# A change to a kernel

A Trainium2 kernel in raw Bass. Each change is traced through the code before it is run; then its result is given, and at the end why.

## The inputs

From the reference program:

~~~python
kernel_name = 'mk_gnn_preln_d4_gnn_r8_f8f24a'
~~~

The reference program's inputs, by name, type and shape:

~~~text
x: float32 [6250, 64]
src: int32 [206250]
dst: int32 [206250]
edge_attr_5: float32 [206250, 5]
edge_attr_64: float32 [206250, 64]
edge_weight: float32 [206250]
L0_gnn_W1: float32 [64, 64]
L0_gnn_b1: float32 [64]
L0_gnn_W2: float32 [64, 64]
L0_gnn_b2: float32 [64]
L0_gnn_W3: float32 [64, 64]
L0_gnn_b3: float32 [64]
L1_gnn_W1: float32 [64, 64]
L1_gnn_b1: float32 [64]
L1_gnn_W2: float32 [64, 64]
L1_gnn_b2: float32 [64]
L2_gnn_Wh: float32 [64, 64]
L2_gnn_bh: float32 [64]
L2_gnn_Wm: float32 [64, 64]
L2_gnn_bm: float32 [64]
L2_gnn_We: float32 [192, 64]
L2_gnn_be: float32 [64]
L2_gnn_Wl: float32 [64, 64]
L2_gnn_r1_W1: float32 [64, 64]
L2_gnn_r1_b1: float32 [64]
L2_gnn_r1_W2: float32 [64, 64]
L2_gnn_r1_b2: float32 [64]
L2_gnn_r2_W1: float32 [64, 64]
L2_gnn_r2_b1: float32 [64]
L2_gnn_r2_W2: float32 [64, 64]
L2_gnn_r2_b2: float32 [64]
L2_gnn_r3_W1: float32 [64, 64]
L2_gnn_r3_b1: float32 [64]
L2_gnn_r3_W2: float32 [64, 64]
L2_gnn_r3_b2: float32 [64]
L3_gnn_W_lin: float32 [64, 128]
L3_gnn_b_lin: float32 [128]
L3_gnn_W_edge: float32 [5, 128]
L3_gnn_b_edge: float32 [128]
L3_gnn_att: float32 [1, 2, 128]
L3_gnn_bias: float32 [64]
~~~

## The kernel

This version passes the check below. Parts that the changes do not touch are left out, as marked.

~~~python
from contextlib import ExitStack
import concourse.bass as bass
from concourse import mybir
F32 = mybir.dt.float32
BF16 = mybir.dt.bfloat16
F16 = mybir.dt.float16
I32 = mybir.dt.int32
ALU = mybir.AluOpType
ACT = mybir.ActivationFunctionType
AX = mybir.AxisListType
P = 128
D = 64
# ... lines 13 to 15 left out
NP = NH * P
# ... lines 17 to 20 left out
CE = NB * BC
# ... lines 22 to 25 left out
TT = -(-TMAX // (4 * U)) * 4 * U
# ... lines 27 to 34 left out
OFF = 4
SPLIT = 8
TA = 4 * P
FA, FB = 8, 12
SLICE = P // SPLIT
PARTS3 = 4
SLICE3 = P // PARTS3
LAG = 8
MASK = -1e25
RD = 2
NB5 = 5
HEADS = 2
LN_EPS = 1e-5
SLOPE = 0.2
BIG = 1e30
# ... lines 50 to 55 stand in the diff
KA = D + 1 + NB5
TQ = TT // 4
PAIRS = U // 2
HI_BITS = 6
assert FA < FB and 4 * U * (FB + 1) <= TA < TT and NG % 4 == 0
assert NG % 8 == 0 and NH <= 1 << HI_BITS and PAIRS * HI_BITS <= 24 and TQ <= 512
PW = HEADS * D + 2 * HEADS
TAIL = HEADS * (NB5 + 1)
MS, ND = 256, 512
NBS, NBD = -(-NP // MS), -(-NP // ND)
SD = NBD
NBLK = NBS * SD + SD + 1
BLK = MS // P * ND
PAD_NODE = 6400
W = 8
TRIO = 3 * W
# ... lines 72 to 74 left out
BITS = 32
# ... lines 76 to 82 left out
assert CE % (4 * TRIO) == 0 and N <= PAD_NODE < 1 << 13 and PAD_NODE // P >= NH and PAD_NODE // MS == NBS
assert PUT_LOOPS == 2 * HALF + 1 and 0 <= H_REST < GROUPS
PART = 5
# ... lines 86 to 88 left out
LASTSUB = (NP - FULL * ND) // P
DUOS = FULL // 2
assert LASTSUB == 1 and NH == 2 * NBS - 1
assert NBS == PART * 5 and FULL % 4 == 0 and PARTS % 4 == 0
# ... lines 93 to 99 left out
assert PARTS % SLOTS16 == 0 and MAIN % 2 == 0 and len(ROUNDS) < PART and NBD == 2 * DUOS + 1 and E // (EXACT + 1) < P
TR_L2, TR_MEAN, TR_BACK, TR_ATT, TR_TAIL = 4, 5, 6, 7, 8
EV_PQ, EV_ATT, EV_TAIL = 5, 7, 8
# ... lines 103 to 109 left out
def build(nc, a, out):
    ctx = ExitStack()
    with ctx:
        def sb(name, shape, dt=F32):
            return ctx.enter_context(nc.sbuf_tensor(name, shape, dt))
# ... lines 115 to 121 left out
        q_table = [nc.dram_tensor(f"q_table{k}", (NP, D), F32).ap() for k in range(2)]
        lo_row = nc.dram_tensor("lo_row", (TT, P), BF16).ap()
        h_table = nc.dram_tensor("h_table", (NP, HW), F32).ap()
# ... lines 125 to 127 left out
        ident = sb("ident", [P, P])
# ... lines 129 to 134 left out
        arena = sb("arena", [P, 12 * CE + TT])
        col = lambda n, dt=F32: arena[:, n * CE:(n + 1) * CE].bitcast(dt)
        hi_f = [col(4), col(2)]
        lo_f = [col(5), col(3)]
        key_i = [col(1, I32), col(0, I32)]
        key_a = col(6, I32)
        tmp_i = col(11, I32)
        bit_i = col(10, I32)
        mask = col(8, I32)
        scan = col(9)
        zeros = col(10)
        pos_f = col(11)
        hi_scratch = arena[0:1, 11 * CE:11 * CE + TT]
        tile_ge = arena[:, 9 * CE:9 * CE + TT]
        full_slot = [arena[:, r * PART * BLK:(r + 1) * PART * BLK] for r in range(SLOTS32)]
        half_slot = [arena[:, r * PART * BLK // 2:(r + 1) * PART * BLK // 2].bitcast(F16) for r in (2, 3, 4, 5, 0, 1, 6, 7)]
# ... lines 151 to 157 stand in the diff
        oht = [edge[:, o4 + n * U * P:o4 + (n + 1) * U * P] for n in range(2)]
        o4 += 2 * U * P
        lo_bc = [edge[:, o4 + n * U * P // 2:o4 + (n + 1) * U * P // 2].bitcast(BF16) for n in range(4)]
        assert o4 + 2 * U * P <= 12 * CE + TT - 2 * NP
        acc_a = arena[:, 0:NH * LA]
        aend = NH * LA
        proj = arena[:, aend:aend + NH * PW].rearrange("p (h w) -> p h w", w=PW)
        gat8 = [arena[:, aend + n * U * HW:aend + (n + 1) * U * HW].rearrange("p (u w) -> p u w", u=U) for n in range(8)]
        aend += 8 * U * HW
        assert NH * PW <= 8 * U * HW
        masked = arena[:, aend:aend + 2 * U * P]
        aend += 2 * U * P
        wrow = [arena[:, aend + n * U * LA:aend + (n + 1) * U * LA].rearrange("p (u h w) -> p u h w", u=U, h=HEADS) for n in range(2)]
        aend += 2 * U * LA
        rec_flat = arena[:, aend:aend + 8 * U * 10].rearrange("p (t r) -> p t r", r=10)
        rec8 = [arena[:, aend + n * U * 10:aend + (n + 1) * U * 10].rearrange("p (u r) -> p u r", u=U) for n in range(8)]
        aend += 8 * U * 10
        ai_tab = arena[:, aend:aend + NH * HEADS]
        aend += NH * HEADS
        assert aend <= 12 * CE + TT
# ... lines 178 to 191 left out
        assert TX * RD <= 2 * CE + CE // 2
# ... lines 193 to 216 left out
        h_wide = sb("h_wide", [D, 2 * CH * P])
# ... lines 218 to 230 left out
        hist16 = arena[:, 8 * CE:8 * CE + 512 + U * P].bitcast(BF16)
# ... lines 232 to 240 left out
        halves = lambda t, n: t[n * D:(n + 1) * D]
# ... lines 242 to 259 left out
        assert 2 * ND + P + OHB * P // 2 <= 2 * U * P
# ... lines 261 to 272 left out
        pen10 = h_flat[:, 0:NG * 10]
        pen_sb = h_flat[0:1, 0:NG * 10].rearrange("o (g h a) -> o g h a", h=HEADS, a=5)
        pen_eq = acc_flat[0:1, 0:NG * PAIRS]
        lo_l3 = [gat_flat[:, n * U * P // 2:(n + 1) * U * P // 2].bitcast(BF16) for n in range(4)]
        oht_l3 = [onehot_t[:], pay[:].rearrange("p q u r -> p (q u r)")[:, 0:U * P]]
        tails = h_flat[:, 0:NH * TAIL].rearrange("p (h w) -> p h w", w=TAIL)
        same = [ctx.enter_context(nc.psum_tensor(f"same{n}", [P, W * P], F32)) for n in range(2)]
        bank = [same[n // 2][:, n % 2 * 512:(n % 2 + 1) * 512] for n in range(4)]
        bank += [ctx.enter_context(nc.psum_tensor(f"bank{n}", [P, 512], F32)) for n in range(4, 8)]
        w_conv = [sb(f"w_conv{k}", [2 * D, D]) for k in range(5)]
        b_conv = [sb(f"b_conv{k}", [2 * D, 1]) for k in range(5)]
        CONVS = ["L0_gnn_W1", "L0_gnn_W2", "L0_gnn_W3", "L1_gnn_W1", "L1_gnn_W2"]
        MLPS = ["h", "r1_1", "r1_2", "m", "r2_1", "r2_2", "r3_1", "r3_2"]
        mlp_name = {"h": ("Wh", "bh"), "m": ("Wm", "bm")}
# ... lines 287 to 295 stand in the diff
        o5, o6 = 2 * HEADS * D, (2 + NB5) * HEADS * D
        att_bc = hs_flat[:, 0:o5].rearrange("p (h t d) -> p h t d", h=HEADS, t=2)
        we5_bc = hs_flat[:, o5:o6].rearrange("p (k h d) -> p k h d", k=NB5, h=HEADS)
        be5_bc = hs_flat[:, o6:o6 + HEADS * D].rearrange("p (h d) -> p h d", h=HEADS)
        w5 = sb("w5", [P, HEADS, NB5])
        c0 = sb("c0", [P, HEADS])
        w_tail = sb("w_tail", [2 * NB5 + 2, D])
        bias_bc = sb("bias_bc", [P, D])
        rden = sb("rden", [P, NH, HEADS])
        s_const = sem("s_const")
        s_key = sem("s_key")
        s_x0 = sem("s_x0")
        s_x = sem("s_x")
        s_w = sem("s_w")
# ... lines 310 to 362 left out
        n_cp = sem("n_cp")
# ... lines 364 to 366 left out
        f_mm = sem("f_mm")
        f_act = sem("f_act")
        f_res = sem("f_res")
# ... lines 370 to 400 left out
        t_b = sem("t_b")
        t_bt = sem("t_bt")
        t_cb = sem("t_cb")
        t_abs = sem("t_abs")
        t_rel = sem("t_rel")
        t_m = sem("t_m")
        t_ai = sem("t_ai")
        t_nt = sem("t_nt")
        t_mm = sem("t_mm")
        t_s = sem("t_s")
        t_ex = sem("t_ex")
        t_w = sem("t_w")
        t_oh = sem("t_oh")
        t_out = sem("t_out")
# ... lines 415 to 421 stand in the diff
            eng.wait_ge(s, value)
            eng.sem_inc(s_passed, 1)
        def live(i, n):
            return not isinstance(i, int) or 0 <= i * 8 + n < NG
        def eights(eng, body):
            for n in range(-8, 8):
                body(0, n)
            with loop(eng, 1, NG // 8 - 1, long=eng.engine == nc.vector.engine) as i:
                for n in range(8):
                    body(i, n)
            for n in range(8):
                body(NG // 8 - 1, n)
        def nth(i, n, lag=LAG):
            return i * 8 + (n + 1 + lag)
# ... lines 436 to 441 left out
        def conv_groups(k, duo, part):
            at = (k * DUOS + duo) * PART + part
# ... lines 444 to 446 left out
            return range(upto(at), upto(at + 1))
# ... lines 448 to 451 left out
        def _(sp):
            for key, name in ((1, "src"), (0, "dst")):
# ... lines 454 to 458 left out
            rows_of = [a[name + "_t"] for name in ("src", "dst")]
            def load_rows(i, j, r):
                for b in range(3):
                    at = bass.ds(i * (2 * TRIO * P) + (j * TRIO + b * W) * P, W * P)
                    for n in range(2):
                        sp.dma_start(rows_i[r][b * BITS + n * 16:b * BITS + n * 16 + 13, :],
                                     rows_of[n][:, at].to_broadcast([13, W * P])).then_inc(s_rows[r], 16)
# ... lines 466 to 552 left out
                sp.dma_start(lo_row[0:TA].rearrange("(b t) e -> t b e", t=P), lo_sb[:, 0:TA // P, :]).then_inc(d_lo, 16)
                sp.wait_ge(d_lo, 16)
            def store_other_digits():
                full = TT // P
                sp.wait_ge(a_lot, 4)
                sp.dma_start(lo_row[TA:full * P].rearrange("(b t) e -> t b e", t=P), lo_sb[:, TA // P:full, :]).then_inc(d_lo, 16)
                sp.dma_start(lo_row[full * P:TT], lo_sb[0:TT - full * P, full, :]).then_inc(d_lo, 16)
                sp.wait_ge(d_lo, 48)
            lo_rows = lo_row.rearrange("(g u) e -> g (u e)", u=U)
            def load_edges(k, i, n):
                for q in range(SPLIT):
                    ps = slice(q * SLICE, (q + 1) * SLICE)
                    sp.dma_start(pay4[n][ps], rec[ps, bass.ds(i * (4 * U) + n * U, U), :]).then_inc(l_pay[n], 16)
                for q in range(SPLIT):
                    ps = slice(q * SLICE, (q + 1) * SLICE)
# ... lines 568 to 574 stand in the diff
                    load_edges(k, 0, n)
                def more(first, end):
                    with loop(sp, first, end) as i:
                        for n in range(4):
                            sp.wait_ge(l_msg, i * 4 + (k * NG + n - 3 + OFF))
                            sp.wait_ge(l_oht, i * 4 + (k * NG + n - 3 + OFF))
                            load_edges(k, i, n)
                if k:
                    more(1, NG // 4)
                else:
                    more(1, FB)
                    store_other_digits()
                    more(FB, NG // 4)
            store_table(EV_PQ, q_table[0], acc[:])
            store_first_digits()
            load_all_edges(0)
            store_table(EV_PQ + 1, q_table[1], acc[:])
# ... lines 592 to 595 left out
            def parts_of(load, landed):
                for q in range(PARTS3):
                    load(slice(q * SLICE3, (q + 1) * SLICE3)).then_inc(landed, 16)
            def scores(i, n):
                if n % 2 == 0 and live(i, n + 6):
                    at = (n + 6) % 8
                    hold(sp, t_w, nth(i, n - 1))
                    parts_of(lambda ps: sp.dma_start(rec_flat[ps, at * U:(at + 2) * U, :],
                                                     rec[ps, bass.ds(i * (8 * U) + (n + 6) * U, 2 * U), 0:10]), t_rec[at // 2])
# ... lines 605 to 622 left out
        def _(pool):
            nc.gpsimd.memset(ident[:], 0.0).then_inc(s_const, 1)
# ... lines 625 to 639 left out
            nc.gpsimd.affine_select(out=ident[:], in_=ident[:], compare_op=ALU.not_equal, fill=1.0,
# ... lines 641 to 701 left out
            def gathers(table, rows, landed, n):
                for u in range(U):
                    nc.gpsimd.indirect_dma_start(
                        rows[n][:, u, :], None, table,
# ... lines 706 to 721 left out
                score_rows(0, n)
            with loop(pool, 1, NG // 8) as i:
                for n in range(8):
                    score_rows(i, n)
        @block.scalar
        def _(act):
            def load(dst, src):
                act.dma_start(dst, src).then_inc(s_w, 16)
                loads[0] += 1
            loads = [0]
            row = lambda v: v.rearrange("(o d) -> o d", o=1)
            for k, name in enumerate(CONVS):
                for n in range(2):
                    load(halves(w_conv[k], n), a[name])
# ... lines 736 to 745 stand in the diff
            load(w_ew[D:D + 1, HEADS:HEADS + D], row(a["L2_gnn_be"]))
            load(w_ha[:, 0:HEADS * D], a["L3_gnn_W_lin"])
            load(b_ha[:, 0:HEADS * D], row(a["L3_gnn_b_lin"]).to_broadcast([P, HEADS * D]))
            load(hs_flat[:, 0:o5],
                 a["L3_gnn_att"].rearrange("o h d -> o (h d)").to_broadcast([P, HEADS * 2 * D]))
            load(hs_flat[:, o5:o6],
                 a["L3_gnn_W_edge"].rearrange("(o k) d -> o (k d)", o=1).to_broadcast([P, NB5 * HEADS * D]))
            load(hs_flat[:, o6:o6 + HEADS * D], row(a["L3_gnn_b_edge"]).to_broadcast([P, HEADS * D]))
            for hd in range(HEADS):
                o = hd * (NB5 + 1)
                load(w_tail[o:o + NB5, :], a["L3_gnn_W_edge"][:, hd * D:(hd + 1) * D])
                load(w_tail[o + NB5:o + NB5 + 1, :], row(a["L3_gnn_b_edge"][hd * D:(hd + 1) * D]))
            load(bias_bc[:], row(a["L3_gnn_bias"]).to_broadcast([P, D]))
            assert loads[0] == W_LOADS, loads[0]
# ... lines 760 to 776 left out
            def fill_record(pair, q, more=True):
                cols = bass.ds(pair * (2 * U) + q * U, U)
                act.copy(ring_i[:, q, :], pos_r[:, cols])
                act.copy(pay[:, q, :, 0], key_f0[:, cols])
                act.copy(pay[:, q, :, 1], lo_r[:, cols])
                act.wait_ge(d_attr[q], pair * 48 + 48)
                act.copy(pay[:, q, :, 2:2 + NB5], a5[:, q])
                for b in range(4):
                    act.wait_ge(p_pre, pair * 8 + (q * 4 + b + 1))
                    last = act.copy(pay[:, q, 2 * b:2 * b + 2, S5:RW],
# ... lines 787 to 795 left out
            def low_digits(key, column, number, q):
                act.wait_ge(p_hist, number + 1)
                for u in range(U):
                    last = act.activation(bh_lo[:, q, u, :], iota_lo[:], ACT.Abs, bias=lo_f[key][:, bass.ds(column + u, 1)], scale=-1.0)
                last.then_inc(a_far, 1)
                act.wait_ge(a_far, number + 1)
                act.activation(bh_lo[:, q], bh_lo[:, q], ACT.Relu, bias=1.0, scale=-1.0).then_inc(a_oh, 1)
# ... lines 803 to 818 left out
            def node_copies(tr, ev, dst, rows):
                for c, (_, n) in enumerate(CHUNKS):
                    act.wait_ge(n_tr, NCH * tr + c + 1)
                    if c >= 2:
                        act.wait_ge(n_mm, NCH * ev + c - 1)
                    act.copy(dst[0:rows, c % 2, 0:n * P], bank[c % 2][0:rows, 0:n * P]).then_inc(n_cp, 1)
# ... lines 825 to 847 left out
            def outputs(k):
                fn = ACT.Identity if k in (2, 4) else ACT.Relu
                for n in range(DUOS):
# ... lines 851 to 854 left out
                    cols = out_t[:, n * ND:(n + 1) * ND]
                    act.activation(cols, cols, fn, bias=b_conv[k][:, 0:1]).then_inc(a_out, 1)
                act.wait_ge(e_scaled, (k + 1) * (DUOS + 1))
                act.activation(out_tail, out_tail, fn, bias=b_conv[k][0:D, 0:1]).then_inc(a_out, 1)
            act.wait_ge(v_put, TRIOS)
            for n in range(DUOS):
                act.wait_ge(p_dinv, n + 1)
                act.copy(dinv_t[n], bank[n % 2][:]).then_inc(a_dinv, 1)
            act.wait_ge(p_dinv, DUOS + 1)
            act.copy(dinv_tail, bank[2][0:D, 0:P]).then_inc(a_dinv, 1)
# ... lines 865 to 869 left out
            outputs(3)
            outputs(4)
            root(3)
            act.wait_ge(s_w, 16 * W_LOADS)
            for q in range(2):
                act.wait_ge(d_scat[q], EI * 16 * U)
            act.wait_ge(d_tab[0], 16)
            act.dma_start(tabs[1][:, TA:TT, :], rec_src.rearrange("(p t) r -> p t r", p=P)[:, TA:TT, 0:RD]).then_inc(d_tab[1], 16)
            def digit_rows(b):
                act.wait_ge(p_lot, b + 1)
                if b < 3:
                    act.copy(lo_sb[:, 4 * b:4 * b + 4, :], bank[b][:].rearrange("p (b e) -> p b e", b=4)).then_inc(a_lot, 1)
                else:
                    act.copy(lo_sb[:, 12, :], bank[b][:, 0:P])
# ... lines 884 to 895 stand in the diff
                    act.wait_ge(l_lo[n], i * (16 * SPLIT) + (k * (NG // 4) + 1) * 16 * SPLIT)
                    act.activation(lo_bc[n], lo_bc[n], ACT.Abs, bias=neg_p[:, 0:1]).then_inc(l_abs, 1)
                def onehot_rows(i, n):
                    act.wait_ge(l_abs, i * 4 + (G + n + 1))
                    act.wait_ge(l_mm, i * 4 + (G + n - 1 + OFF))
                    act.activation(oht[n % 2], lo_bc[n], ACT.Relu, bias=1.0, scale=-1.0).then_inc(l_oht, 1)
                def silu(i, n):
                    act.wait_ge(l_z, i * 4 + (G + n + 1 + OFF))
                    act.wait_ge(l_out, i * 4 + (G + n - 1 + OFF))
                    act.activation(msg[n % 2], gat4[n], ACT.Silu).then_inc(l_fn, 1)
                def group(i, n, left=4):
                    if left > 2:
                        distance(i + (n + 2) // 4, (n + 2) % 4)
                    if left > 1:
# ... lines 910 to 927 left out
            layer_act(0, "h", FT[1])
            digit_rows(0)
            propagate_act(0)
            layer_act(1, "r1_1", FT[2])
            layer_act(2, "r1_2", FT[2])
            layer_act(3, "m", FT[1])
            layer_act(4, "r2_1", FT[2])
            layer_act(5, "r2_2", FT[2])
            layer_act(6, "r3_1", FT[2])
            layer_act(7, "r3_2", FT[2])
# ... lines 938 to 940 left out
            def scores(i, n):
# ... lines 942 to 944 left out
                if live(i, n + 3):
                    act.wait_ge(t_bt, nth(i, n + 3))
                    act.wait_ge(d_bst, nth(i, n + 1) * 16)
                    act.copy(b_sb[(n + 1) % 2], bank[(n + 1) % 2][0:2 * U, 0:P]).then_inc(t_cb, 1)
                if live(i, n + 2):
                    his = buckets(act, 1, i, n + 2, 8)
                    for b in range(PAIRS):
                        last = act.copy(nt[(n + 2) % 4][:, 0:2, b + 1], ai_tab[:, bass.ds(his[b] * HEADS, HEADS)])
# ... lines 953 to 955 left out
                    act.activation(oht_l3[n % 2], lo_l3[(n + 2) % 4], ACT.Relu, bias=1.0, scale=-1.0).then_inc(t_rel, 1)
                if live(i, n + 3):
                    done = i * (32 * PARTS3) + ((n + 3) // 4 + 1) * 16 * PARTS3
                    act.wait_ge(t_lo[(n + 3) % 4], done)
                    act.activation(lo_l3[(n + 3) % 4], lo_l3[(n + 3) % 4], ACT.Abs, bias=neg_p[:, 0:1]).then_inc(t_abs, 1)
# ... lines 961 to 963 left out
        def _(pe):
            mm = nc.tensor.matmul
            pe.wait_ge(s_const, 11)
            for key in (1,):
                pe.wait_ge(v_l[2 * key], NH)
                mm(bank[0][:, 0:NH], tri[:], cnt[:], start=True, stop=True)
                mm(bank[1][:, 0:NH], ones[:], cnt[:], start=True, stop=True).then_inc(p_base, 1)
                pe.wait_ge(v_base, 1)
                for j in range(4):
                    last = mm(bank[2 + j][0:1, 0:TQ], not_first[0:NH, :], tile_ge[0:NH, j * TQ:(j + 1) * TQ],
                              start=True, stop=True)
                last.then_inc(p_hi, 1)
            def edge_terms(pair, q):
                pe.wait_ge(d_attr[q], pair * 48 + 48)
                for b in range(4):
                    pe.wait_ge(a_pre, pair * 8 + (q * 4 + b + 1))
                    for j in range(2):
                        at = attr_in[q][:, (2 * b + j) * P:(2 * b + j + 1) * P]
                        last = mm(bank[4 + b % 2][:, j * (RW - S5):(j + 1) * (RW - S5)], at, w_ew[:], start=True, stop=True)
                    last.then_inc(p_pre, 1)
            def hist_group(number, q):
                pe.wait_ge(v_oh, number + 1)
                pe.wait_ge(a_oh, number + 1)
                for u in range(U):
                    last = mm(bank[6][:, 0:NH], bh_lo[:, q, u, :], bh_hi[:, q, u, :], start=False, stop=False)
                last.then_inc(p_hist, 1)
            def hist_begin(key):
                if key:
                    pe.wait_ge(v_hist, key)
# ... lines 993 to 999 stand in the diff
                        pe.wait_ge(v_h, wait_h)
# ... lines 1001 to 1007 stand in the diff
                if chunk:
                    chunk(0)
                for c, (_, n) in enumerate(CHUNKS):
                    if chunk:
                        if c + 1 < NCH:
                            chunk(c + 1)
                        pe.wait_ge(n_cp, NCH * tr + c + 1)
                    if c >= 2:
                        pe.wait_ge(n_ev, NCH * ev + c - 1)
                    for j in range(n):
                        b, o = bank[2 + c % 2], j * width
                        if o + width > 512:
                            b, o = bank[4 + c % 2], 0
                        last = mm(b[:, o:o + width], lhs(c, j), weights(c) if callable(weights) else weights, start=True, stop=True)
                    last.then_inc(n_mm, 1)
            def spread_dinv():
                for c, (c0_, n) in enumerate(CHUNKS):
# ... lines 1025 to 1028 left out
                    for j in range(n):
                        last = mm(halves(b, half)[:, j * P:(j + 1) * P], dinv[:, c0_ + j:c0_ + j + 1].to_broadcast([P, D]), ident[:],
# ... lines 1031 to 1033 left out
            def rank_heavy():
                pe.wait_ge(v_heavy, 1)
                mm(bank[3][:, 0:NH], tri[:], heavy_at[:], start=True, stop=True)
                mm(bank[3][:, D:D + NH], ones[:], heavy_at[:], start=True, stop=True).then_inc(p_hoh, 1)
            def heavy_round(k, r):
# ... lines 1039 to 1041 left out
                for j in range(n):
                    first, end = b0 + j == 0, b0 + j == NH - 1
                    if k == 0:
                        last = mm(bank[0][:, 0:2], heavy_oh[:, j, :], node_ids[:, b0 + j, :], start=first, stop=end)
                    else:
                        mm(bank[0][:, 0:D], heavy_oh[:, j, :], hs_hi[:, b0 + j, :], start=first, stop=end)
                        last = mm(bank[1][:, 0:2 * D], heavy_oh[:, j, :], hs_low[:, b0 + j].rearrange("p q d -> p (q d)"),
# ... lines 1049 to 1060 left out
            def conv(k):
# ... lines 1062 to 1064 left out
                for duo in range(DUOS):
                    sums = [halves(bank[6 + duo % 2], n) for n in range(2)]
# ... lines 1067 to 1069 left out
                    for part in range(PART):
                        g = duo * 2 * PART + part * 2
                        moving = [cells(landed(k, g + n)) for n in range(2)]
                        for piece in range(pieces):
                            if piece == 1 and duo == 0 and part < 2:
                                pe.wait_ge(v_split, (k - 1) * 3 + part + 1)
                            for cell in range(PART):
                                for half in range(2):
                                    m = (part * PART + cell) * 2 + half
                                    if m < NH:
                                        last = [mm(sums[n], stationary(k, piece, m), moving[n][:, cell, half * ND:(half + 1) * ND],
# ... lines 1081 to 1088 left out
                    if k:
                        pe.wait_ge(v_split, k * 3)
                        pe.wait_ge(v_excess, (k - 1) * DUOS + duo + 2)
                        for n in range(2):
                            last[n] = mm(sums[n], hs_heavy[:], excess_in[:, n * ND:(n + 1) * ND], start=False, stop=False)
                    for j in range(ND // P):
                        for n in range(2):
                            last[n] = mm(sums[n][:, j * P:(j + 1) * P], hs[:, (duo * 2 + n) * (ND // P) + j, :], ident[:],
# ... lines 1097 to 1103 left out
                for n, (half, s0, count) in enumerate(TAILS):
                    moving = tail_cells(landed(k, MAIN + n))
                    for piece in range(pieces):
                        for cell in range(count):
                            last = mm(sums, stationary(k, piece, (s0 + cell) * 2 + half), moving[:, cell, :],
# ... lines 1109 to 1111 left out
                if k:
                    mm(sums, hs_heavy[:], excess_tail[:], start=False, stop=False)
                mm(sums, hs[:, NH - 1, :], ident[:], start=False, stop=True).then_inc(e_part, 1)
            def out_chunk(c, j):
                if c == 2 * DUOS:
                    return out_tail
                return halves(out_t, c % 2)[:, c // 2 * ND + j * P:c // 2 * ND + (j + 1) * P]
            def project_out(k):
                for c, (_, n) in enumerate(CHUNKS):
# ... lines 1121 to 1124 left out
                    for j in range(n):
                        last = mm(bank[2 + c % 2][:, j * D:(j + 1) * D], out_chunk(c, j), halves(w_conv[k], c % 2), start=True, stop=True)
                    last.then_inc(n_mm, 1)
            def back(k, tr):
                for c, (_, n) in enumerate(CHUNKS):
                    if c % 2 == 0:
                        pe.wait_ge(a_out, k * (DUOS + 1) + c // 2 + 1)
                    if c >= 2:
                        pe.wait_ge(n_cp, NCH * tr + c - 1)
                    for j in range(n):
                        o = c % 2 * D
                        last = nc.tensor.transpose(bank[c % 2][:, j * D:(j + 1) * D], out_chunk(c, j), ident[o:o + D, o:o + D])
                    last.then_inc(n_tr, 1)
            def same_edges():
                def tile(i, n):
                    trio, t = n // TRIO, n % W
                    rows = bits[trio % 2][n % TRIO // W * BITS:(n % TRIO // W + 1) * BITS]
# ... lines 1142 to 1144 left out
                    for half in range(2):
                        mm(bank[2 * (n % 2) + half], rows[:, t * P:(t + 1) * P], rows[:, half * 512:(half + 1) * 512],
                           start=True, stop=half != t // 4)
                    mm(same[n % 2][:, t * P:(t + 1) * P], ident16[:], later16[:], start=False, stop=True).then_inc(p_same, 1)
# ... lines 1149 to 1176 left out
            pe.wait_ge(s_w, 16 * W_LOADS)
            for k in range(5):
                if k in (0, 3):
                    tr = 0 if k == 0 else 2
                    project(k, lambda c, j: hT[:, c % 2, j * P:(j + 1) * P], w_conv[k][0:D, :], D,
                            tr=tr, chunk=transposes(tr, 1 if k == 0 else 2))
# ... lines 1183 to 1186 left out
                    with loop(pe, HALF // 2, HALF) as i:
                        two_stretches(i, GROUPS + H_REST - HALF * H_LOOP)
                    hist_end(1)
                    stretch(2 * HALF, None)
                    pe.wait_ge(v_same, CE + 2)
                    rank_heavy()
                    spread_dinv()
                conv(k)
                if k in (2, 4):
                    back(k, 1 if k == 2 else 3)
            def digit_rows(b):
                for j in range(4):
                    m = min(P, TT - (4 * b + j) * P)
                    if m > 0:
# ... lines 1201 to 1216 stand in the diff
                    word = i * 4 + n
                    his = buckets(pe, 1, i, n, 4)
                    pe.wait_ge(l_oht, word + (G + 1 + OFF))
                    pe.wait_ge(l_z, word + (G - 1 + OFF))
                    for u in range(U):
                        last = mm(bank[4 + n % 2][:, u * D:(u + 1) * D], oht[n % 2][:, u * P:(u + 1) * P],
                                  hs_flat[:, bass.ds(his[u // 2] * D, D)], start=True, stop=True)
                    last.then_inc(l_mm, 1)
                def sums(i, n):
                    word = i * 4 + n
                    pe.wait_ge(l_oh, word + (G + 1))
                    pe.wait_ge(l_msg, word + (G + 1 + OFF))
                    pe.wait_ge(l_add, i * (4 * PAIRS) + (n + G - 1 + OFF) * PAIRS)
                    for u in range(U):
                        last = mm(bank[6 + n % 2][:, u // 2 * D:(u // 2 + 1) * D], onehot[:, n % 2, u, :],
# ... lines 1232 to 1235 left out
                    with loop(pe, first, end) as i:
                        for n in range(4):
                            look_up(i + (n + 1) // 4, (n + 1) % 4)
                            sums(i, n)
                if k:
                    groups(0, NG // 4 - 1)
                else:
                    groups(0, FA)
                    pe.wait_ge(d_tab[1], 16)
                    for b in range(1, 4):
                        digit_rows(b)
                    groups(FA, NG // 4 - 1)
                for n in range(4):
                    if n < 3:
# ... lines 1250 to 1280 stand in the diff
            project(EV_ATT, lambda c, j: hT[:, c % 2, j * P:(j + 1) * P], w_ha[:], PW,
                    tr=TR_ATT, chunk=transposes(TR_ATT, 5))
            def scores(i, n):
                if live(i, n + 3):
                    pe.wait_ge(t_b, nth(i, n + 3))
                    pe.wait_ge(t_cb, nth(i, n + 1))
                    nc.tensor.transpose(bank[(n + 1) % 2][0:2 * U, 0:P], b_e[(n + 3) % 4], ident[:]).then_inc(t_bt, 1)
                if live(i, n + 1):
                    pe.wait_ge(t_nt, nth(i, n + 1))
                    pe.wait_ge(t_rel, nth(i, n + 1))
                    pe.wait_ge(t_s, nth(i, n - 1))
                    for u in range(U):
                        last = mm(bank[6 + (n + 1) % 2][:, u * 4:(u + 1) * 4], oht_l3[(n + 1) % 2][:, u * P:(u + 1) * P],
                                  nt[(n + 1) % 4][:, :, u // 2 + 1], start=True, stop=True)
                    last.then_inc(t_mm, 1)
                if live(i, n):
# ... lines 1297 to 1299 left out
                    for u in range(U):
                        o = u // 2 % 2 * LA
                        last = mm(bank[2 + 2 * (n % 2) + u // 4][:, o:o + LA], onehot[:, n % 2, u, :],
# ... lines 1303 to 1305 left out
            project(EV_TAIL, lambda c, j: tail_t[:, c % 2, j * P:(j + 1) * P], w_tail[:], D,
                    tr=TR_TAIL, chunk=transposes(TR_TAIL, 6, src=tails, width=TAIL))
        @block.vector
        def _(dve):
            v = nc.vector
            do = Chain(dve, v_ch)
            def wide(ap, width):
                return ap.unsqueeze(2).to_broadcast([P, ap.shape[1], width])
# ... lines 1314 to 1328 left out
            do(v.tensor_tensor(not_first[:], ones[:, 0:1], ident[:, 0:1], ALU.subtract))
            do(v.tensor_copy(ident16[:], ident[:]))
# ... lines 1331 to 1348 left out
            src, dst = key_i[1], key_i[0]
            do(v.tensor_scalar(key_a, src, 8, None, ALU.logical_shift_right))
            do(v.tensor_scalar(bit_i, dst, 9, None, ALU.logical_shift_right))
            do(v.scalar_tensor_tensor(key_a, key_a, float(SD), bit_i, ALU.mult, ALU.add))
            do(v.tensor_scalar(key_a, key_a, 17, None, ALU.logical_shift_left))
            for part, keep_bits, shift in ((src, P - 1, 10), (src, P, 2), (dst, ND - 1, 0)):
                do(v.tensor_scalar(bit_i, part, keep_bits, shift, ALU.bitwise_and, ALU.logical_shift_left))
                do(v.tensor_tensor(key_a, key_a, bit_i, ALU.bitwise_or))
            def rank(key):
# ... lines 1358 to 1373 left out
                do(v.tensor_tensor(diag[0:NH, :], first_tile[0:NH, :], ident[0:NH, 0:NH], ALU.mult))
# ... lines 1375 to 1410 left out
            def hist_group(key, column, number, q):
                dve.wait_ge(p_hist, number + 1)
                cols = bass.ds(column, U)
                v.tensor_tensor(bh_hi[:, q], iota_hi[:].unsqueeze(1).to_broadcast([P, U, NH]),
                                wide(hi_f[key][:, cols], NH), ALU.is_equal).then_inc(v_oh, 1)
# ... lines 1416 to 1486 left out
            dve.wait_ge(s_w, 16 * W_LOADS)
            for part in range(2):
                o = HEADS * D + (1 - part) * HEADS
                for rows, tile in ((D, w_ha), (P, b_ha)):
                    both = acc_flat[0:rows, 0:HEADS * D].rearrange("p (h d) -> p h d", h=HEADS)
                    do(v.tensor_tensor(both, tile[:, 0:HEADS * D].rearrange("p (h d) -> p h d", h=HEADS),
                                       att_bc[0:rows, :, part, :], ALU.mult))
# ... lines 1494 to 1574 left out
            for k in range(5):
                for c, (c0_, n) in enumerate(CHUNKS):
                    dve.wait_ge(n_mm, NCH * k + c + 1)
                    v.tensor_tensor(hs[:, c0_:c0_ + n, :],
                                    bank[2 + c % 2][:, 0:n * D].rearrange("p (h d) -> p h d", d=D),
                                    wide(dinv[:, c0_:c0_ + n], D), ALU.mult).then_inc(n_ev, 1)
# ... lines 1581 to 1612 left out
                if k in (2, 4):
                    for c, (c0_, n) in enumerate(CHUNKS):
                        dve.wait_ge(n_tr, NCH * (1 if k == 2 else 3) + c + 1)
                        xs = x[:, c0_:c0_ + n, :]
                        v.tensor_tensor(xs, xs, bank[c % 2][:, 0:n * D].rearrange("p (h d) -> p h d", d=D), ALU.add)\
                            .then_inc(n_cp, 1)
                    dve.wait_ge(n_cp, NCH * (2 if k == 2 else 4))
# ... lines 1620 to 1624 left out
            def propagate(k):
                if k:
                    dve.wait_ge(d_table, 16)
                for c, (c0_, n) in enumerate(CHUNKS):
                    dve.wait_ge(n_mm, NCH * (EV_PQ + k) + c + 1)
                    pq = bank[2 + c % 2][:, 0:n * 2 * D].rearrange("p (h d) -> p h d", d=2 * D)
                    do(v.tensor_copy(hs[:, c0_:c0_ + n, :], pq[:, :, 0:D]))
                    v.tensor_copy(acc[:, c0_:c0_ + n, :], pq[:, :, D:2 * D]).then_inc(n_ev, 1)
                if k == 1:
                    for c, (c0_, n) in enumerate(CHUNKS):
                        dve.wait_ge(n_tr, NCH * TR_BACK + c + 1)
                        xs = x[:, c0_:c0_ + n, :]
                        v.tensor_tensor(xs, xs, bank[c % 2][:, 0:n * D].rearrange("p (h d) -> p h d", d=D), ALU.add)\
                            .then_inc(n_cp, 1)
# ... lines 1639 to 1684 left out
                edge_part(0, 0)
                for n in range(4):
                    group(0, n, first=n == 0)
                def groups(first, end):
                    with loop(dve, first, end) as i:
                        for n in range(4):
                            group(i, n)
                if k:
                    groups(1, NG // 4 - 1)
                else:
                    groups(1, FB)
                    dve.wait_ge(d_tab[1], 16)
                    groups(FB, NG // 4 - 1)
                for n in range(4):
# ... lines 1699 to 1714 stand in the diff
            residual(7, 3, FT[2])
            propagate(1)
            do(v.tensor_tensor(acc[:], acc[:], wide(mean_w[:], D), ALU.mult))
            dve.wait_ge(n_cp, NCH * (TR_BACK + 1))
            do(v.tensor_tensor(x[:], x[:], acc[:], ALU.add))
            norm_relu(3)
            for c, (c0_, n) in enumerate(CHUNKS):
                dve.wait_ge(n_mm, NCH * EV_ATT + c + 1)
                m = min(n, 3)
                last = v.tensor_tensor(proj[:, c0_:c0_ + m, :],
                                       bank[2 + c % 2][:, 0:m * PW].rearrange("p (h d) -> p h d", d=PW),
                                       b_ha[:].unsqueeze(1).to_broadcast([P, m, PW]), ALU.add)
                if n > 3:
                    do(last)
                    last = v.tensor_tensor(proj[:, c0_ + 3, :], bank[4 + c % 2][:, 0:PW], b_ha[:], ALU.add)
# ... lines 1730 to 1760 left out
            def mask_scores(i, n):
                dve.wait_ge(t_bb[n % 2], i * (64 * PARTS3) + (n // 2 + 1) * 16 * PARTS3)
                dve.wait_ge(t_abs, nth(i, n))
                for b in range(PAIRS):
                    e = slice(b * 2 * P, (b + 1) * 2 * P)
# ... lines 1766 to 1792 left out
            def weighted(i, n):
# ... lines 1794 to 1796 left out
                for u0 in (0, U // 2):
                    us = slice(u0, u0 + U // 2)
# ... lines 1799 to 1894 left out
            for c, (c0_, n) in enumerate(CHUNKS):
                dve.wait_ge(n_mm, NCH * EV_TAIL + c + 1)
                xs = x[:, c0_:c0_ + n, :]
# ... lines 1898 to 1901 left out
def kernel(**inputs):
# ... lines 1903 to 1907 left out
    for name, value in inputs.items():
        v = np.ascontiguousarray(value)
        if name == "edge_weight":
            continue
        if name in ("src", "dst"):
# ... lines 1913 to 1915 left out
            aps[name + "_t"] = nc.dram_tensor("in_" + name + "_t", t.shape, mybir.dt.from_np(t.dtype), kind="ExternalInput").ap()
        elif name in ("edge_attr_5", "edge_attr_64"):
            v = np.concatenate([v, np.zeros((EP - E, v.shape[1]), v.dtype)])
            if name == "edge_attr_5":
                t = np.ascontiguousarray(v.reshape(P, CE, NB5).transpose(2, 1, 0)).reshape(NB5, CE * P)
                arrays["in_edge_attr_5t"] = t
                aps["edge_attr_5t"] = nc.dram_tensor("in_edge_attr_5t", t.shape, mybir.dt.from_np(t.dtype), kind="ExternalInput").ap()
# ... lines 1923 to 1925 left out
        aps[name] = nc.dram_tensor("in_" + name, v.shape, mybir.dt.from_np(v.dtype), kind="ExternalInput").ap()
# ... lines 1927 to 1929 left out
~~~

## The check

Each version is built for the chip and then run in the instruction-level simulator with its race detector on. The run must end, and the outputs must be finite and agree with the reference within bounds. A version can fail by a data race, a semaphore race, a deadlock, NaN or inf, wrong values, a read of memory that it has not written, or a refusal by the build. The simulator fills memory that was never written with NaN and refuses most reads of bytes that still belong to an earlier tile.

## Change 1, to the kernel above

~~~diff
--- before.py
+++ after.py
@@ -50,6 +50,7 @@
 CH = 4
 CHUNKS = [(c, min(CH, NH - c)) for c in range(0, NH, CH)]
 NCH = len(CHUNKS)
+UNITS = -(-NCH // 2)
 LH = D + NB5 + 1
 LA = HEADS * LH
 HW = HEADS * D + HEADS
@@ -151,7 +152,8 @@
         staged = half_slot[6:8]
         cells = lambda slot: slot.rearrange("p (c x) -> p c x", c=PART)
         tail_cells = lambda slot: slot[:, 0:13 * P].rearrange("p (c x) -> p c x", c=13)
-        FT = [arena[0:D, n * NP:(n + 1) * NP] for n in range(3)]
+        FT = [arena[:, n * UNITS * CH * P:(n + 1) * UNITS * CH * P] for n in range(3)]
+        assert 3 * UNITS * CH * P <= 2 * NP
         edge = arena[:, 2 * NP:12 * CE + TT]
         pay4 = [edge[:, n * U * RW:(n + 1) * U * RW].rearrange("p (u r) -> p u r", u=U) for n in range(4)]
         o4 = 4 * U * RW
@@ -287,9 +289,19 @@
         for r in "123":
             for s in "12":
                 mlp_name[f"r{r}_{s}"] = (f"r{r}_W{s}", f"r{r}_b{s}")
-        w_mlp = {m: sb(f"w_{m}", [D, D]) for m in MLPS}
-        b_mlp = {m: sb(f"b_{m}", [D, 1]) for m in MLPS}
-        w_pq = sb("w_pq", [D, 2 * D])
+        w_mlp = {m: sb(f"w_{m}", [2 * D, D]) for m in MLPS}
+        b_mlp = {m: sb(f"b_{m}", [2 * D, 1]) for m in MLPS}
+        w_pq = sb("w_pq", [2 * D, 2 * D])
+        def unit(t, u):
+            if u < UNITS - 1:
+                return t[:, u * CH * P:(u + 1) * CH * P]
+            return t[0:D, u * CH * P:u * CH * P + CHUNKS[-1][1] * P]
+        def of_chunk(t, c, at=0):
+            return halves(t, c % 2)[:, at:at + CHUNKS[c][1] * P]
+        def feat(t, c):
+            return of_chunk(t, c, c // 2 * CH * P)
+        def chunks_upto(u):
+            return min(2 * u + 2, NCH)
         w_ew = sb("w_ew", [KA, HEADS + 2 * D])
         w_ha = sb("w_ha", [D, PW])
         b_ha = sb("b_ha", [P, PW])
@@ -415,7 +427,7 @@
         t_add = sem("t_add")
         t_step = sem("t_step")
         d_out = sem("d_out")
-        W_LOADS = 4 * len(CONVS) + 2 * len(MLPS) + 15
+        W_LOADS = 4 * len(CONVS) + 4 * len(MLPS) + 17
         def loop(eng, first, end, long=False):
             return nc.Fori(first, end, engines=[eng.engine], hint_back_edge=long, head_slot={eng.engine: 0})
         def hold(eng, s, value):
@@ -568,7 +580,6 @@
                     sp.dma_start(lo_bc[n][ps], lo_rows[bass.ds(i * 4 + n, 1), :].to_broadcast([SLICE, U * P])).then_inc(l_lo[n], 16)
             def load_all_edges(k):
                 if k:
-                    sp.wait_ge(f_res, NCH * 4)
                     sp.wait_ge(l_msg, NG + OFF)
                     sp.wait_ge(l_oht, NG + OFF)
                 for n in range(4):
@@ -736,10 +747,12 @@
                     load(halves(b_conv[k], n), a[name.replace("W", "b")].rearrange("(d o) -> d o", o=1))
             for m in MLPS:
                 wn, bn = mlp_name[m]
-                load(w_mlp[m][:], a["L2_gnn_" + wn])
-                load(b_mlp[m][:], a["L2_gnn_" + bn].rearrange("(d o) -> d o", o=1))
-            load(w_pq[:, 0:D], a["L2_gnn_We"][0:D, :])
-            load(w_pq[:, D:2 * D], a["L2_gnn_We"][D:2 * D, :])
+                for n in range(2):
+                    load(halves(w_mlp[m], n), a["L2_gnn_" + wn])
+                    load(halves(b_mlp[m], n), a["L2_gnn_" + bn].rearrange("(d o) -> d o", o=1))
+            for n in range(2):
+                load(halves(w_pq, n)[:, 0:D], a["L2_gnn_We"][0:D, :])
+                load(halves(w_pq, n)[:, D:2 * D], a["L2_gnn_We"][D:2 * D, :])
             act.wait_ge(v_wz, 1)
             load(w_ew[0:D, HEADS:HEADS + D], a["L2_gnn_We"][2 * D:3 * D, :])
             load(w_ew[0:D, HEADS + D:HEADS + 2 * D], a["L2_gnn_Wl"])
@@ -884,12 +897,13 @@
                     act.copy(lo_sb[0:TT % P, 13, :], bank[b][0:TT % P, P:2 * P]).then_inc(a_lot, 1)
             for c, (c0_, n) in enumerate(CHUNKS):
                 act.wait_ge(n_tr, NCH * TR_L2 + c + 1)
-                act.copy(FT[0][:, c0_ * P:(c0_ + n) * P], bank[c % 2][0:D, 0:n * P]).then_inc(n_cp, 1)
+                act.copy(feat(FT[0], c), of_chunk(bank[c % 2], c)).then_inc(n_cp, 1)
             def layer_act(j, m, dst):
-                for c, (c0_, n) in enumerate(CHUNKS):
-                    act.wait_ge(f_mm, NCH * j + c + 1)
-                    act.activation(dst[:, c0_ * P:(c0_ + n) * P], bank[2 + c % 2][0:D, 0:n * P], ACT.Silu,
-                                   bias=b_mlp[m][:, 0:1]).then_inc(f_act, 1)
+                for u in range(UNITS):
+                    rows = slice(0, 2 * D if u < UNITS - 1 else D)
+                    act.wait_ge(f_mm, UNITS * j + u + 1)
+                    act.activation(unit(dst, u), bank[2 + u % 2][rows, 0:unit(dst, u).shape[1]], ACT.Silu,
+                                   bias=b_mlp[m][rows, 0:1]).then_inc(f_act, 1)
             def propagate_act(k):
                 G = k * NG
                 def distance(i, n):
@@ -993,7 +1007,7 @@
                 mm(bank[6][:, 0:NH], zero_bf[:, 0:P], zero_bf[:, 0:NH], start=True, stop=False)
             def hist_end(key):
                 mm(bank[6][:, 0:NH], zero_bf[:, 0:P], zero_bf[:, 0:NH], start=False, stop=True).then_inc(p_hist_end, 1)
-            def transposes(tr, wait_h, src=h, width=D):
+            def transposes(tr, wait_h, src=h, width=D, spread=False):
                 def chunk(c):
                     c0_, n = CHUNKS[c]
                     if c == 0:
@@ -1001,7 +1015,10 @@
                     if c >= 2:
                         pe.wait_ge(n_cp, NCH * tr + c - 1)
                     for j in range(n):
-                        last = nc.tensor.transpose(bank[c % 2][0:width, j * P:(j + 1) * P], src[:, c0_ + j, :], ident[:])
+                        if spread:
+                            last = mm(halves(bank[c % 2], c % 2)[:, j * P:(j + 1) * P], src[:, c0_ + j, :], ident[:], start=True, stop=True)
+                        else:
+                            last = nc.tensor.transpose(bank[c % 2][0:width, j * P:(j + 1) * P], src[:, c0_ + j, :], ident[:])
                     last.then_inc(n_tr, 1)
                 return chunk
             def project(ev, lhs, weights, width, tr=None, chunk=None):
@@ -1201,16 +1218,17 @@
                         last = nc.tensor.transpose(bank[b][0:m, j * P:(j + 1) * P],
                                                    tabs[1][:, (4 * b + j) * P:(4 * b + j) * P + m, 1], ident[:])
                 last.then_inc(p_lot, 1)
-            chunk = transposes(TR_L2, 3)
+            chunk = transposes(TR_L2, 3, spread=True)
             for c in range(NCH):
                 chunk(c)
             def layer_pe(j, m, src, ready, value):
-                pe.wait_ge(ready, value)
-                for c, (c0_, n) in enumerate(CHUNKS):
-                    if c >= 2:
-                        pe.wait_ge(f_act, NCH * j + c - 1)
-                    mm(bank[2 + c % 2][0:D, 0:n * P], w_mlp[m][:], src[:, c0_ * P:(c0_ + n) * P],
-                       start=True, stop=True).then_inc(f_mm, 1)
+                for u in range(UNITS):
+                    pe.wait_ge(ready, value(u))
+                    if UNITS * j + u >= 2:
+                        pe.wait_ge(f_act, UNITS * j + u - 1)
+                    for c in range(2 * u, chunks_upto(u)):
+                        last = mm(of_chunk(bank[2 + u % 2], c), halves(w_mlp[m], c % 2), feat(src, c), start=True, stop=True)
+                    last.then_inc(f_mm, 1)
             def propagate(k):
                 G = k * NG
                 def look_up(i, n):
@@ -1250,31 +1268,35 @@
                         look_up(NG // 4 - 1, n + 1)
                     sums(NG // 4 - 1, n)
             def ft(c, j):
-                return FT[1][:, (c * CH + j) * P:(c * CH + j + 1) * P]
-            layer_pe(0, "h", FT[0], n_cp, NCH * (TR_L2 + 1))
-            pe.wait_ge(f_act, NCH)
-            project(EV_PQ, ft, w_pq[:], 2 * D)
+                return feat(FT[1], c)[:, j * P:(j + 1) * P]
+            copied = lambda tr: lambda u: NCH * tr + chunks_upto(u)
+            units = lambda j: lambda u: UNITS * j + u + 1
+            pq = lambda c: halves(w_pq, c % 2)
+            layer_pe(0, "h", FT[0], n_cp, copied(TR_L2))
+            pe.wait_ge(f_act, UNITS)
+            project(EV_PQ, ft, pq, 2 * D)
             pe.wait_ge(n_ev, NCH * (EV_PQ + 1))
             pe.wait_ge(d_tab[0], 16)
             digit_rows(0)
             propagate(0)
-            chunk = transposes(TR_MEAN, 4)
+            chunk = transposes(TR_MEAN, 4, spread=True)
             for c in range(NCH):
                 chunk(c)
-            layer_pe(1, "r1_1", FT[1], n_cp, NCH * (TR_MEAN + 1))
-            layer_pe(2, "r1_2", FT[2], f_act, NCH * 2)
-            layer_pe(3, "m", FT[1], f_res, NCH)
-            layer_pe(4, "r2_1", FT[1], f_res, NCH * 2)
-            layer_pe(5, "r2_2", FT[2], f_act, NCH * 5)
-            layer_pe(6, "r3_1", FT[1], f_res, NCH * 3)
-            layer_pe(7, "r3_2", FT[2], f_act, NCH * 7)
-            pe.wait_ge(f_res, NCH * 4)
-            project(EV_PQ + 1, ft, w_pq[:], 2 * D)
+            layer_pe(1, "r1_1", FT[1], n_cp, copied(TR_MEAN))
+            layer_pe(2, "r1_2", FT[2], f_act, units(1))
+            layer_pe(3, "m", FT[1], f_res, units(0))
+            layer_pe(4, "r2_1", FT[1], f_res, units(1))
+            layer_pe(5, "r2_2", FT[2], f_act, units(4))
+            layer_pe(6, "r3_1", FT[1], f_res, units(2))
+            layer_pe(7, "r3_2", FT[2], f_act, units(6))
+            pe.wait_ge(f_res, UNITS * 4)
+            project(EV_PQ + 1, ft, pq, 2 * D)
             for c, (c0_, n) in enumerate(CHUNKS):
                 if c >= 2:
                     pe.wait_ge(n_cp, NCH * TR_BACK + c - 1)
                 for j in range(n):
-                    last = nc.tensor.transpose(bank[c % 2][:, j * D:(j + 1) * D], ft(c, j), ident[0:D, 0:D])
+                    o = c % 2 * D
+                    last = nc.tensor.transpose(bank[c % 2][:, j * D:(j + 1) * D], ft(c, j), ident[o:o + D, o:o + D])
                 last.then_inc(n_tr, 1)
             pe.wait_ge(n_cp, NCH * (TR_BACK + 1))
             propagate(1)
@@ -1699,16 +1721,14 @@
                     group(NG // 4 - 1, n, more=False, last=n == 3)
                 gather_sums(NG // 4 - 1, 3)
             def residual(j, n, other):
-                for c, (c0_, m) in enumerate(CHUNKS):
-                    dve.wait_ge(f_act, NCH * j + c + 1)
-                    cols = slice(c0_ * P, (c0_ + m) * P)
-                    v.tensor_tensor(FT[1][:, cols], FT[1][:, cols], other[:, cols], ALU.add).then_inc(f_res, 1)
+                for u in range(UNITS):
+                    dve.wait_ge(f_act, UNITS * j + u + 1)
+                    v.tensor_tensor(unit(FT[1], u), unit(FT[1], u), unit(other, u), ALU.add).then_inc(f_res, 1)
             propagate(0)
             v.tensor_tensor(h[:], acc[:], wide(mean_w[:], D), ALU.mult).then_inc(v_h, 1)
             for c, (c0_, n) in enumerate(CHUNKS):
                 dve.wait_ge(n_tr, NCH * TR_MEAN + c + 1)
-                cols = slice(c0_ * P, (c0_ + n) * P)
-                v.tensor_tensor(FT[1][:, cols], FT[1][:, cols], bank[c % 2][0:D, 0:n * P], ALU.add).then_inc(n_cp, 1)
+                v.tensor_tensor(feat(FT[1], c), feat(FT[1], c), of_chunk(bank[c % 2], c), ALU.add).then_inc(n_cp, 1)
             residual(2, 0, FT[2])
             residual(3, 1, FT[0])
             residual(5, 2, FT[2])
~~~

### Trace

**Step 1. The hunks in order.**
- Constants: adds `UNITS = -(-NCH // 2)`.
- `FT`: three arena views over all 128 partitions, `UNITS * CH * P` columns each.
- Weights: `w_mlp`, `b_mlp` and `w_pq` grow to `2 * D` rows. Adds `unit`, `of_chunk`, `feat` and `chunks_upto`.
- `W_LOADS`: the count changes.
- `load_all_edges`: the wait on `f_res` is removed.
- ACT loads: each MLP weight and bias is loaded twice, and so is `w_pq`.
- ACT copies and `layer_act`: they run per unit on `bank[2 + u % 2]`, with `f_mm` and `f_act`.
- `transposes`: gains `spread`, a matmul into a half of `bank[c % 2]`.
- `layer_pe`: per unit, with a new `ready` value and a new `f_act` guard.
- `ft`, `pq`, the layer calls and the transposes back: re-indexed.
- `residual` and the mean add: per unit and per chunk half.

**Step 2. Sizes.** `PAD_NODE // MS == NBS` gives 6400 // 256 = 25. `NH == 2 * NBS - 1` gives 49, so NP = 6272. With CH = 4, `CHUNKS` has 13 entries, the last of length 1. NCH = 13 and UNITS = 7. One FT view is 7 × 512 = 3584 columns. Three take 10752, and 2·NP = 12544, so the new assert holds. Unit 6 holds chunk 12 alone: `t[0:D, 3072:3200]`, and chunk 12 is even, so half 0 is right. Units 0 to 5 hold two full chunks each, so no unwritten half is read.

**Step 3. Loads.** The MLP loads go from 16 to 4 × 8 = 32, matching `4 * len(MLPS)`. `w_pq` goes from 2 loads to 4, matching 15 to 17. The `assert loads[0] == W_LOADS` holds. A tile of fewer partitions reserves its bytes on every partition anyway, so 64 to 128 rows costs no space.

**Step 4. Does FT now meet other arena data?** The old `FT[0]` and `FT[1]` covered columns 0 to 12543 of partitions 0 to 63, and the new views lie inside those columns. A full-height buffer there would already have met the old views. A buffer only in the upper partitions is not visible in the printed lines. `edge` begins at 2·NP, so FT no longer overlaps it.

**Step 5. Removed wait.** `sp.wait_ge(f_res, NCH * 4)` kept the second pass's edge loads off the old `FT[2]`, which ran into `edge`. That overlap is gone. For slot reuse, the loop waits `l_msg` at `i * 4 + (k * NG + n - 3 + OFF)`. At i = 1, n = 0 this is 1 + OFF, which is group 0 finished. `NG + OFF` therefore means every first-pass group is finished, and the `l_oht` wait is the same. Both waits remain, so slot reuse has the same protection as inside the loop.

**Step 6. Spread matmuls.** `src[:, c0_ + j, :]` is [128, 64] stationary and `ident` is [128, 128] moving. The output is [64, 128], in partitions `c % 2 * 64` onward, which is src transposed. Each write starts and stops at once, so nothing accumulates. ACT or DVE reads the same half of `bank[c % 2]` and writes the same half of FT. The partitions agree, and `pe.wait_ge(n_cp, NCH * tr + c - 1)` guards reuse two chunks later.

**Step 7. Layer matmul operands.** `halves(w_mlp[m], c % 2)` and `feat(src, c)` start on the same partition, and the output is the matching half of the bank. The two chunks of a unit use different quadrants of one bank. The Trainium skill's PSUM page puts the `first_mm` clear at bank × written quadrants, so neither chunk clears the other's bits. Two row tiles do write one bank, which that page quotes AWS as warning against; its measured error is for one bank × quadrant, and these differ. This alone does not decide.

**Step 8. PSUM reuse inside a layer.** PE waits `pe.wait_ge(f_act, UNITS * j + u - 1)` and writes `bank[2 + u % 2]`. For j = 1, u = 2 (index 9) the guard is 8, so indices 0 to 7 have been read. The previous user of bank 2 is index 7 (u = 0), which is covered. At u = 6 (index 13) the guard is 12, and the previous user is u = 4, index 11, also covered.

**Step 9. Does the guard hold across a layer boundary?** The bank follows `u % 2`, while the guard counts `UNITS * j + u`, and UNITS is odd.
- Layer 1, u = 6: index 13, bank 2, rows 0:64, columns 0:128.
- Layer 2, u = 0: index 14, bank 2 again. The guard is `f_act >= 7 * 2 + 0 - 1 = 13`, so indices 0 to 12 are done. Index 13 is not.

The other wait is `ready`: `layer_pe(2, "r1_2", FT[2], f_act, units(1))`, whose value at u = 0 is 7 + 0 + 1 = 8. That is weaker. The old code closed this with `f_act, NCH * 2`, which required the whole previous layer.

PE therefore issues index 13's matmul, waits only for ACT to finish index 12, and then writes bank 2, partitions 0:64, columns 0:511. ACT is due to read columns 0:128 of the same rows for index 13, after `act.wait_ge(f_mm, 14)`. No wait puts that read before PE's write. ACT's in-order queue makes it start index 13 only after index 12, which is exactly when PE is released.

At u = 1 the guard is 14 and bank 3's previous user is index 12, so only u = 0 is exposed.

**Step 10. The other boundaries.** Layer 0 to 1 is closed, because PE waits `f_act, UNITS` before the projection. Layer 3 starts on `f_res` 1, which implies only `f_act` 15. Its guard is 20, and index 20 in bank 2 stays unread. Layers 4 to 7 have the same shape: `ready` at u = 0 asks only for an early unit of the preceding layer.

**Step 11. FT reuse under unit-wise waits.** ACT's layer 4 writes `FT[2]` after PE waited `f_res >= 7 + u + 1`, which passes all of `residual(2, ...)`. Layer 3 writes `FT[1]` unit u after the matmul of that unit and `f_res >= u + 1`. In-place layers 2 and 5 write a unit only after its own matmul. These close.

**Step 12. Remaining places.** `project` accepts a callable `weights`, and `pq(c)` and `ft(c, j)` share a half. `pe.wait_ge(f_res, UNITS * 4)` matches four residuals of 7. The transposes back use `ident[o:o + D, o:o + D]` on matching rows.

**Step 13. Weighing.** The build-time counts and shapes hold. The earliest fault is in bank 2 between layers 1 and 2: PE's write at index 14 against ACT's read at index 13, unordered on every schedule. Wrong values could follow from the overwritten columns, but the race detector should report the unordered pair first. The forecast is a data race in PSUM.

Verdict before the run: it fails with a data race (chance of passing: 4 in 100).

### Result

The version failed with a data race.

~~~text
PsumBankConflict: PSUM bank conflict (core 0): PE WRITE(same1) and the earlier Activation READ(same1) both use PSUM bank 2, partitions 0-31, and nothing orders them: the earlier instruction is Activation instruction #6765 and engine PE is only synchronized with Activation instructions through #6764.
Prior Instruction I-19053 : ACT Activation wait:S[f_mm]>=14 out=[dt.float32@arena_set+10240:[[21312, 64], [1, 128]]] in=[dt.float32@same1_set:[[1024, 64], [1, 128]], dt.float32@b_r1_1_set:[[1, 64], [1, 1]], 1, 0] func=ActivationFunctionType.Silu  update:S[f_act]++1
Current Instruction I-39793 :  PE Matmult wait:S[f_act]>=13 out=[dt.float32@same1_set:[[1024, 64], [1, 512]]] in=[dt.float32@arena_set+7168:[[21312, 64], [1, 512]], dt.float32@w_r1_2_set:[[64, 64], [1, 64]]] start_tensor_calc=True stop_tensor_calc=True tile_size=(64, 64) tile_position=(0, 0) 
~~~

## Trying a fix

Step 9 found it: Activation #6765, waiting `f_mm` >= 14, reads bank 2 while the PE write waits only for `f_act` >= 13. Selecting banks by `UNITS * j + u` on both engines makes the existing guard correct at every boundary, retaining unit-wise overlap.

~~~diff
--- before.py
+++ after.py
@@ -903,5 +903,5 @@
                     rows = slice(0, 2 * D if u < UNITS - 1 else D)
                     act.wait_ge(f_mm, UNITS * j + u + 1)
-                    act.activation(unit(dst, u), bank[2 + u % 2][rows, 0:unit(dst, u).shape[1]], ACT.Silu,
+                    act.activation(unit(dst, u), bank[2 + (UNITS * j + u) % 2][rows, 0:unit(dst, u).shape[1]], ACT.Silu,
                                    bias=b_mlp[m][rows, 0:1]).then_inc(f_act, 1)
             def propagate_act(k):
@@ -1228,5 +1228,5 @@
                         pe.wait_ge(f_act, UNITS * j + u - 1)
                     for c in range(2 * u, chunks_upto(u)):
-                        last = mm(of_chunk(bank[2 + u % 2], c), halves(w_mlp[m], c % 2), feat(src, c), start=True, stop=True)
+                        last = mm(of_chunk(bank[2 + (UNITS * j + u) % 2], c), halves(w_mlp[m], c % 2), feat(src, c), start=True, stop=True)
                     last.then_inc(f_mm, 1)
             def propagate(k):
~~~

Index 14 now shares bank 2 with index 12, whose read the wait for 13 covers; index 13 moves to bank 3. The same arithmetic holds through layer 7. Both projections wait for all preceding reads, so a changed starting bank is safe there. No count or space total changes. The main risk is a second fault after layer 1, likely in a left-out arena use, but the printed unit-wise waits close, so passing is likely. Chance of passing: 88 in 100.

The patched version passed the check.

The run confirms that banks chosen by the running unit index, on PE and Activation alike, satisfy the existing guard; the patched version was not run on a chip. The patch cures the fault: it leaves index 14's write in bank 2, moves index 13's write and read to bank 3, and adds no wait. It gives up neither the per-unit overlap nor any part of the change. Both printed lines that choose a layer's bank are mended, and the printed code shows no further place to mend.

## Why change 1 failed

The deciding rule, that two engines must not use one bank and quadrant unordered, comes from the message and the Trainium skill's PSUM page. Before the change `pe.wait_ge(ready, value)` asked for the whole preceding layer. A chip could be harmed when the two overlap in time (not run): that page gives `PSUM_COLLISION` and mostly wrong data for the colliding reader, and PE may also overwrite unread columns.

The trace in hindsight. The forecast was right, and step 9 decided it. Step 1 has one false bullet: only `layer_act` runs per unit on `bank[2 + u % 2]` with `f_mm` and `f_act`, while the ACT copies still run per chunk on `bank[c % 2]` with `n_tr` and `n_cp`, as step 6 says. Step 9's columns 0:511 should be 0:512, the 512 columns that the message prints. Neither slip bears on the forecast. Step 10's later boundaries recount correctly; they are the same fault, and the patched version's running parity closes them too. Step 4 rests on left-out lines for buffers only in the upper partitions. The pass shows that the simulator accepts the FT layout, the removed `f_res` wait and step 7's two row tiles in one bank, though no run tested these alone. It does not settle that last doubt for a chip, where AWS warns of row tiles sharing a bank.

To carry over. When whole-layer waits become per-unit waits, check that the reuse guard covers the last use of each buffer across the layer boundary too. With two buffers, an index that restarts in each layer and a guard that counts on through the layers fall out of step when the number of units per layer is odd.
